# Perceiver block: cross-attention, rotary causal self-attention, top-two routed low-rank experts

A Trainium2 kernel in Tile, and a series of changes to it. Each change is traced through the code, then its result is given.

For each of 16 batches the kernel runs four generators, `score`, `attend`, `inner` and `experts`, and the main loop advances them by `step` so that stages of neighbouring batches interleave. TensorE does the matmuls and the transposes into eight PSUM banks (`ps_tr` 3, `ps_sc` 2, `ps_acc` 3); VectorE and ScalarE empty them into SBUF tiles, and GpSimd takes some elementwise work and the gathers of the expert rows. The prologue multiplies the down and up weights into `w["q"]`, `w["k"]` and `w["v"]`, passing them through `pT` tiles. Every matmul and transpose is wrapped in `tc.keep_in_program_order`, as are the loads issued while `written` is true, so TensorE follows the order of the steps. Other ready work may be reordered, subject to its data and to the slots of each tag.

## The inputs

The reference program's inputs, by name, type and shape:

~~~text
x: float32 [16, 128, 512]
ctx_1024: float32 [16, 2048, 512]
L0_attn_Wq_down: float32 [512, 1024]
L0_attn_Wk_down: float32 [512, 1024]
L0_attn_Wv_down: float32 [512, 1024]
L0_attn_Wq_up_c: float32 [64, 16]
L0_attn_Wq_up_e: float32 [64, 16]
L0_attn_Wk_up_c: float32 [64, 16]
L0_attn_Wk_up_e: float32 [64, 16]
L0_attn_Wv_up: float32 [64, 32]
L0_attn_Wc: float32 [512, 512]
L0_ffn_Wr: float32 [8, 512]
L0_ffn_A: float32 [8, 64, 512]
L0_ffn_Bw: float32 [8, 512, 64]
~~~

## The kernel

This version passes the check below.

~~~python
import math
from contextlib import ExitStack
import numpy as np
import concourse.bass as bass
import concourse.tile as tile
from concourse import bacc, mybir
from concourse._compat import with_exitstack
from concourse.bass_utils import run_bass_kernel_spmd
F32 = mybir.dt.float32
I32 = mybir.dt.int32
U32 = mybir.dt.uint32
AF = mybir.ActivationFunctionType
ALU = mybir.AluOpType
AX = mybir.AxisListType
PSUM = bass.MemoryType.PSUM
P = 128
B, S, V, D = 16, 128, 2048, 512
H, L, DH = 16, 64, 32
DE = DH // 2
E, R = 8, 64
KC = D // P
VC = V // 512
HC = H // 4
TOP = 2
EPS = 1e-5
SCALE = 1.0 / math.sqrt(DH)
NEG = -1e30
C_ID, C_MASK, C_COS, C_SIN, C_BLK = 0, 128, 256, 384, 512
C_ONE, C_TWO, C_ONER, C_TWOR, C_RANK, C_P = 514, 515, 516, 517, 518, 519
C_N = 520
PARTNERS = [i ^ 1 for i in range(DH)]
def constants():
    c = np.zeros((P, C_N), np.float32)
    c[:, C_ID : C_ID + P] = np.eye(P)
    c[:, C_MASK : C_MASK + P] = np.where(np.tril(np.ones((S, S), bool)), 0.0, NEG)
    inv = (1.0 / np.float32(10000.0) ** (np.arange(0, DE, 2, dtype=np.float32) / DE)).astype(np.float32)
    freqs = np.arange(S, dtype=np.float32)[:, None] * inv[None, :]
    emb = np.concatenate((freqs, freqs), axis=-1)
    cos, sin = np.ones((DH, S), np.float32), np.zeros((DH, S), np.float32)
    cos[DE:] = np.cos(emb).T
    sin[DE:] = np.sin(emb).T * np.tile(np.array([-1.0, 1.0], np.float32), DE // 2)[:, None]
    c[:, C_COS : C_COS + S] = np.tile(cos, (4, 1))
    c[:, C_SIN : C_SIN + S] = np.tile(sin, (4, 1))
    c[:, C_BLK : C_BLK + 2] = np.arange(P)[:, None] // 32 % 2 == np.arange(2)[None, :]
    at = np.arange(P)
    c[:, C_ONE], c[:, C_TWO] = at < R, at >= R
    c[:, C_ONER], c[:, C_TWOR] = R * (at < R), R * (at >= R)
    c[:, C_RANK], c[:, C_P] = at % R, at
    return c
@with_exitstack
def perceiver_block(ctx: ExitStack, tc: tile.TileContext, io: dict, out: bass.AP):
    nc = tc.nc
    const = ctx.enter_context(tc.tile_pool(name="const", bufs=1))
    p1 = ctx.enter_context(tc.tile_pool(name="p1", bufs=1))
    p2 = ctx.enter_context(tc.tile_pool(name="p2", bufs=2))
    p3 = ctx.enter_context(tc.tile_pool(name="p3", bufs=3))
    p4 = ctx.enter_context(tc.tile_pool(name="p4", bufs=4))
    p5 = ctx.enter_context(tc.tile_pool(name="p5", bufs=5))
    ps_tr = ctx.enter_context(tc.tile_pool(name="ps_tr", bufs=3, space=PSUM))
    ps_sc = ctx.enter_context(tc.tile_pool(name="ps_sc", bufs=2, space=PSUM))
    ps_acc = ctx.enter_context(tc.tile_pool(name="ps_acc", bufs=3, space=PSUM))
    cst = const.tile([P, C_N], F32, name="cst")
    nc.gpsimd.dma_start(cst, io["consts"])
    ident = cst[:, C_ID : C_ID + P]
    ones = const.tile([P, P], F32, name="ones")
    nc.gpsimd.memset(ones, 1.0)
    mhalf = const.tile([P, 1], F32, name="mhalf")
    nc.gpsimd.memset(mhalf, -0.5)
    def matmul(*args, **kwargs):
        tc.keep_in_program_order(nc.tensor.matmul(*args, **kwargs))
    def transpose(*args):
        tc.keep_in_program_order(nc.tensor.transpose(*args))
    written = True
    def load(*args):
        dma = nc.sync.dma_start(*args)
        if written:
            tc.keep_in_program_order(dma)
    def bank(pool, tag, name):
        return pool.tile([P, 512], F32, tag=tag, name=name)
    def column(at):
        return cst[:, at : at + 1]
    def layernorm(src, name, n=P, tag="h"):
        stats = p2.tile([P, 6], F32, tag="stats", name=f"st_{name}")[:n]
        nc.vector.bn_stats(stats, src)
        mv = p2.tile([P, 2], F32, tag="mv", name=f"mv_{name}")[:n]
        nc.vector.bn_aggr(mv, stats)
        rstd = p2.tile([P, 1], F32, tag="rstd", name=f"rs_{name}")[:n]
        nc.gpsimd.tensor_scalar_add(rstd, mv[:, 1:2], EPS)
        nc.gpsimd.tensor_tensor(rstd, rstd, mhalf[:n], ALU.pow)
        h = (p2 if tag == "h" else p1).tile([P, D], F32, tag=tag, name=f"{tag}_{name}")[:n]
        nc.vector.tensor_scalar(h, src, mv[:, 0:1], rstd, ALU.subtract, ALU.mult)
        return h
    def transposed(src, dst, name, at=(0, 1, 2, 3)):
        tr = bank(ps_tr, "tr", f"tr_{name}")
        for c, i in enumerate(at):
            transpose(tr[:, c * P : (c + 1) * P], src[:, i * P : (i + 1) * P], ident)
        nc.scalar.copy(dst, tr.rearrange("p (c t) -> p c t", c=4))
    def turn(src, at, name):
        t = p5.tile([P, 4, P], F32, tag="pT", name=f"pT_{name}")
        transposed(src, t, f"p_{name}", at)
        return t
    w = {}
    def load_weight(n, tag="ctxT"):
        down[n] = []
        for g in range(2):
            t = p4.tile([P, 4, D], F32, tag=tag, name=f"down_{n}_{g}")
            load(
                t, io[f"W{n}_downT"][g * 512 : (g + 1) * 512].rearrange("(a p) c -> p a c", p=P)
            )
            down[n].append(t)
    up = const.tile([P, 3, DH], F32, name="up")
    down = {}
    def fold_products(i, n, g):
        banks = [bank(ps_acc, "acc", f"fold_{n}_{g}_{j}") for j in range(2)]
        for a in range(4):
            for j, ps in enumerate(banks):
                rows = slice(j * L, (j + 1) * L)
                matmul(
                    ps[a * DH : (a + 1) * DH, :], up[rows, i, :], down[n][g][rows, a, :],
                    start=True, stop=True,
                )
        folded = []
        for j, ps in enumerate(banks):
            t = p5.tile([P, D], F32, tag="pT", name=f"folded_{n}_{g}_{j}")
            (nc.vector.tensor_copy if j else nc.scalar.copy)(t, ps)
            folded.append(t)
        return folded
    def fold_turned(n, g, folded):
        if n not in w:
            w[n] = const.tile([P, KC, D], F32, name=f"w_{n}")
        by_head = w[n].rearrange("p c (g a j e) -> p c g a j e", g=2, a=4, j=2)
        for j, t in enumerate(folded):
            tr = bank(ps_tr, "tr", f"tr_fold_{n}_{g}_{j}")
            for c in range(KC):
                transpose(tr[:, c * P : (c + 1) * P], t[:, c * P : (c + 1) * P], ident)
            (nc.vector.tensor_copy if j else nc.scalar.copy)(
                by_head[:, :, g, :, j, :], tr.rearrange("p (c a e) -> p c a e", c=KC, a=4)
            )
    xs, turned_cts, cts = {}, {}, {}
    scores, firsts, values, lasts, routes = {}, {}, {}, {}, {}
    def load_x(b):
        xs[b] = p3.tile([P, D], F32, tag="x", name=f"x_{b}")
        load(xs[b], io["x"][b])
    def load_turned(b, vs=range(VC)):
        for v in vs:
            t = p4.tile([P, KC, 512], F32, tag="ctxT", name=f"ctxT_{b}_{v}")
            load(t, io["ctxT"][b, v])
            turned_cts.setdefault(b, []).append(t)
    def load_ctx(b, vs=range(VC)):
        for v in vs:
            t = p4.tile([P, 4, D], F32, tag="ctx", name=f"ctx_{b}_{v}")
            load(
                t, io["ctx"][b, v * 512 : (v + 1) * 512].rearrange("(p j) d -> p j d", j=4)
            )
            cts.setdefault(b, []).append(t)
    def score(b):
        h = layernorm(xs[b], f"1_{b}")
        yield
        hT = p2.tile([P, KC, S], F32, tag="hT1", name=f"hT1_{b}")
        transposed(h, hT, f"1_{b}")
        yield
        sc = p2.tile([P, V], F32, tag="sc", name=f"sc_{b}")
        mx = p2.tile([P, VC], F32, tag="mx", name=f"mx_{b}")
        for v, ct in enumerate(turned_cts.pop(b)):
            ps = bank(ps_sc, "sc", f"psc_{b}_{v}")
            for c in range(KC):
                matmul(ps, hT[:, c, :], ct[:, c, :], start=(c == 0), stop=(c == KC - 1))
            nc.vector.tensor_scalar(
                sc[:, v * 512 : (v + 1) * 512], ps, 1.0, None, ALU.mult, ALU.max,
                accum_out=mx[:, v : v + 1],
            )
            if v < VC - 1:
                yield
        nm = p2.tile([P, 1], F32, tag="nm", name=f"nm_{b}")
        nc.vector.tensor_reduce(nm, mx, AX.X, ALU.max, negate=True)
        den = p2.tile([P, 1], F32, tag="den", name=f"den_{b}")
        nc.scalar.activation(sc, sc, AF.Exp, bias=nm, accum_out=den)
        rden = p2.tile([P, 1], F32, tag="rden", name=f"rden_{b}")
        nc.vector.reciprocal(rden, den)
        scores[b] = (sc, rden)
        yield
    def attend(b):
        sc, rden = scores.pop(b)
        acc = bank(ps_acc, "acc", f"av_{b}")
        turned = [turn(sc, range(4 * i, 4 * i + 4), f"{b}_{i}") for i in range(2)]
        yield
        for v, ct in enumerate(cts.pop(b)):
            now = turned.pop(0)
            for j in range(4):
                matmul(
                    acc, now[:, j, :], ct[:, j, :],
                    start=(v == 0 and j == 0), stop=(v == VC - 1 and j == 3),
                )
            if v + 2 < VC:
                turned.append(turn(sc, range(4 * (v + 2), 4 * (v + 2) + 4), f"{b}_{v + 2}"))
            if v < VC - 1:
                yield
        x1 = p2.tile([P, D], F32, tag="x1", name=f"x1_{b}")
        nc.vector.scalar_tensor_tensor(x1, acc, rden, xs.pop(b), ALU.mult, ALU.add)
        firsts[b] = (x1, layernorm(x1, f"2_{b}"))
        yield
    def inner(b):
        x1, h = firsts.pop(b)
        hT = p1.tile([P, KC, S], F32, tag="hT2", name=f"hT2_{b}")
        transposed(h, hT, f"2_{b}")
        yield
        heads_first = {}
        for n in ("q", "k"):
            ps = bank(ps_acc, "acc", f"{n}_{b}")
            for m in range(HC):
                for c in range(KC):
                    matmul(
                        ps[:, m * P : (m + 1) * P], w[n][:, c, m * P : (m + 1) * P], hT[:, c, :],
                        start=(c == 0), stop=(c == KC - 1),
                    )
            partner = p1.tile([P, HC, S], F32, tag=f"{n}P", name=f"{n}P_{b}")
            nc.vector.stream_shuffle(partner.rearrange("p c t -> p (c t)"), ps, PARTNERS)
            t = p1.tile([P, HC, S], F32, tag=f"{n}T", name=f"{n}T_{b}")
            nc.vector.tensor_tensor(
                t, ps.rearrange("p (c t) -> p c t", c=HC),
                cst[:, None, C_COS : C_COS + S].to_broadcast([P, HC, S]), ALU.mult,
            )
            nc.gpsimd.tensor_tensor(
                partner, partner, cst[:, None, C_SIN : C_SIN + S].to_broadcast([P, HC, S]), ALU.mult
            )
            nc.vector.tensor_tensor(t, t, partner, ALU.add)
            heads_first[n] = t
            yield
        qT, kT = heads_first["q"], heads_first["k"]
        vv = p2.tile([P, D], F32, tag="vv", name=f"vv_{b}")
        ps = bank(ps_acc, "acc", f"v_{b}")
        for c in range(KC):
            matmul(ps, hT[:, c, :], w["v"][:, c, :], start=(c == 0), stop=(c == KC - 1))
        nc.scalar.copy(vv, ps)
        values[b] = (x1, vv)
        yield
        att = p1.tile([P, H, S], F32, tag="att", name=f"att_{b}")
        nmx = p2.tile([P, H], F32, tag="nmx", name=f"nmx_{b}")
        sm = p2.tile([P, H], F32, tag="sm", name=f"sm_{b}")
        rsm = p2.tile([P, H], F32, tag="rsm", name=f"rsm_{b}")
        kbs = []
        for c in range(HC):
            kb = p4.tile([P, 2, S], F32, tag="kb", name=f"kb_{b}_{c}")
            nc.vector.tensor_tensor(
                kb,
                kT[:, c : c + 1, :].to_broadcast([P, 2, S]),
                cst[:, C_BLK : C_BLK + 2, None].to_broadcast([P, 2, S]),
                ALU.mult,
            )
            kbs.append(kb)
        pss = [
            bank(pool, tag, f"pss_{b}_{tag}_{half}")
            for pool, tag in ((ps_sc, "sc"), (ps_acc, "acc")) for half in range(2)
        ]
        for c, kb in enumerate(kbs):
            for half in range(2):
                of = slice(half * 2 * DH, (half + 1) * 2 * DH)
                matmul(
                    pss[c // 2 * 2 + half][:, c % 2 * 2 * S : (c % 2 + 1) * 2 * S],
                    qT[of, c, :], kb[of].rearrange("p h t -> p (h t)"),
                    start=True, stop=True,
                )
        for group, ps in enumerate(pss):
            hs = slice(4 * group, 4 * group + 4)
            nc.vector.tensor_tensor(
                att[:, hs, :],
                ps.rearrange("p (h t) -> p h t", h=4),
                cst[:, None, C_MASK : C_MASK + S].to_broadcast([P, 4, S]),
                ALU.add,
            )
            nc.vector.tensor_reduce(nmx[:, hs], att[:, hs, :], AX.X, ALU.max)
            nc.vector.tensor_scalar_mul(nmx[:, hs], nmx[:, hs], -SCALE)
            for i in range(hs.start, hs.stop):
                nc.scalar.activation(
                    att[:, i, :], att[:, i, :], AF.Exp,
                    bias=nmx[:, i : i + 1], scale=SCALE, accum_out=sm[:, i : i + 1],
                )
            nc.vector.reciprocal(rsm[:, hs], sm[:, hs])
            nc.vector.tensor_tensor(
                att[:, hs, :], att[:, hs, :], rsm[:, hs, None].to_broadcast([P, 4, S]), ALU.mult
            )
        yield
        flat = att.rearrange("p h t -> p (h t)")
        def heads(c):
            first = c // 2 * 8 + c % 2 * 2
            return first, first + 1, first + 4, first + 5
        now = [turn(flat, heads(c), f"a_{b}_{c}") for c in range(HC)]
        yield
        acc = bank(ps_acc, "acc", f"y_{b}")
        for c in range(HC):
            for j in range(4):
                at = c * P + j * DH
                matmul(
                    acc[j * DH : (j + 1) * DH, c * P : (c + 1) * P],
                    vv[:, at : at + DH], now[c][:, j, :], start=True, stop=True,
                )
        yT = p1.tile([P, HC, S], F32, tag="yT", name=f"yT_{b}")
        nc.scalar.copy(yT, acc.rearrange("p (c t) -> p c t", c=HC))
        yield
        acc = bank(ps_acc, "acc", f"o_{b}")
        for c in range(HC):
            matmul(acc, yT[:, c, :], w["c"][:, c, :], start=(c == 0), stop=(c == HC - 1))
        x2 = p2.tile([P, D], F32, tag="x2", name=f"x2_{b}")
        nc.vector.tensor_tensor(x2, acc, x1, ALU.add)
        lasts[b] = (x2, layernorm(x2, f"3_{b}"))
        yield
    def small(b, n, tag, dtype=F32):
        return p2.tile([P, n], dtype, tag=f"g_{tag}", name=f"g_{tag}_{b}")
    def shares(b, first):
        share, part = small(b, E * KC, "share"), small(b, E, "part")
        share = share.rearrange("p (e c) -> p e c", e=E)
        nc.vector.tensor_tensor(
            share,
            w["r"].rearrange("p c e -> p e c"),
            first[:, None, :].to_broadcast([P, E, KC]),
            ALU.mult,
        )
        nc.vector.tensor_reduce(part, share, AX.X, ALU.add)
        return part
    def route(b, part):
        lg = bank(ps_tr, "tr", f"lg_{b}")
        matmul(lg[:, :E], ones, part, start=True, stop=True)
        z, top, best = small(b, E, "z"), small(b, 8, "top"), small(b, 8, "best", U32)
        nc.vector.tensor_copy(z, lg[:, :E])
        nc.vector.max(top, z)
        nc.vector.max_index(best, top, z)
        at, row, rows = small(b, TOP, "at"), small(b, 1, "row"), small(b, 1, "rows", I32)
        blocks = small(b, TOP, "blocks", I32)
        nc.vector.tensor_copy(at, best[:, :TOP])
        nc.vector.tensor_scalar(blocks, at, float(P), column(C_P), ALU.mult, ALU.add)
        nc.vector.tensor_scalar(row, at[:, 1:2], column(C_TWOR), column(C_RANK), ALU.mult, ALU.add)
        nc.vector.scalar_tensor_tensor(rows, at[:, 0:1], column(C_ONER), row, ALU.mult, ALU.add)
        each = p1.tile([P, TOP, KC * R], F32, tag="each", name=f"each_{b}")
        for i in range(TOP):
            nc.gpsimd.indirect_dma_start(
                each[:, i, :], None, io["A"],
                bass.IndirectOffsetOnAxis(ap=blocks[:, i : i + 1], axis=0),
            )
        wb = p2.tile([P, D], F32, tag="wb", name=f"wb_{b}")
        nc.gpsimd.indirect_dma_start(
            wb, None, io["BT"], bass.IndirectOffsetOnAxis(ap=rows, axis=0)
        )
        wa = p2.tile([P, KC, TOP, R], F32, tag="wa", name=f"wa_{b}")
        nc.gpsimd.tensor_copy(
            wa.rearrange("p c i r -> p i c r"), each.rearrange("p i (c r) -> p i c r", c=KC)
        )
        wa = wa.rearrange("p c i r -> p c (i r)")
        nm, ex, dn, gate = small(b, 1, "nm"), small(b, 1, "ex"), small(b, 1, "dn"), small(b, 1, "gate")
        nc.vector.tensor_scalar_mul(nm, top[:, 0:1], -1.0)
        nc.scalar.activation(ex, top[:, 1:2], AF.Exp, bias=nm)
        nc.vector.tensor_scalar_add(dn, ex, 1.0)
        nc.vector.reciprocal(dn, dn)
        nc.vector.tensor_scalar(gate, ex, column(C_TWO), column(C_ONE), ALU.mult, ALU.add)
        nc.vector.tensor_scalar(gate, gate, dn, None, ALU.mult)
        routes[b] = (wa, wb, gate)
    def early(b):
        x1, vv = values[b]
        def column_of(row, name):
            tr = bank(ps_tr, "tr", f"tr_{name}")
            for c in range(KC):
                matmul(tr[:, c : c + 1], row[:, c * P : (c + 1) * P], ones[:1, :1], start=True, stop=True)
            return tr[:, :KC]
        column = column_of(vv[:1, :], f"v0_{b}")
        v0 = small(b, KC, "v0")
        nc.vector.tensor_copy(v0, column)
        yield
        acc = bank(ps_acc, "acc", f"o0_{b}")
        for c in range(KC):
            matmul(acc[:1, :], v0[:, c : c + 1], w["c"][:, c, :], start=(c == 0), stop=(c == KC - 1))
        row = p1.tile([1, D], F32, tag="row", name=f"row_{b}")
        nc.vector.tensor_tensor(row, acc[:1, :], x1[:1, :], ALU.add)
        h = layernorm(row, f"row_{b}", 1, "hrow")
        yield
        part = shares(b, column_of(h, f"row_{b}"))
        yield
        route(b, part)
        yield
    def experts(b):
        x2, h = lasts.pop(b)
        res = p2.tile([P, D], F32, tag="res", name=f"res_{b}")
        nc.gpsimd.tensor_tensor(res, x2, h, ALU.add)
        hT = p2.tile([P, KC, S], F32, tag="hT3", name=f"hT3_{b}")
        transposed(h, hT, f"3_{b}")
        yield
        if b not in routes:
            route(b, shares(b, hT[:, :, 0]))
            yield
        wa, wb, gate = routes.pop(b)
        ps = bank(ps_acc, "acc", f"mid_{b}")
        for c in range(KC):
            matmul(ps[:, :S], wa[:, c, :], hT[:, c, :], start=(c == 0), stop=(c == KC - 1))
        mid = p2.tile([P, S], F32, tag="mid", name=f"mid_{b}")
        nc.scalar.activation(mid, ps[:, :S], AF.Copy, scale=gate)
        yield
        o = p2.tile([P, D], F32, tag="o", name=f"out_{b}")
        n = D // 2 if b == B - 1 else D
        for at in range(0, D, n):
            cols = slice(at, at + n)
            ps = bank(ps_acc, "acc", f"ffn_{b}_{at}")
            matmul(ps[:, cols], mid, wb[:, cols], start=True, stop=True)
            nc.vector.tensor_tensor(o[:, cols], ps[:, cols], res[:, cols], ALU.add)
            (nc.sync if b == B - 1 else nc.gpsimd).dma_start(out[b][:, cols], o[:, cols])
        yield
    gens = {}
    def step(kind, b, n=1):
        if not 0 <= b < B:
            return
        if (kind, b) not in gens:
            gens[kind, b] = kind(b)
        for _ in range(n):
            next(gens[kind, b])
    load_x(0)
    load_turned(0, [0])
    load_x(1)
    load_turned(0, [1, 2, 3])
    for v in range(VC):
        load_turned(1, [v])
        load_ctx(0, [v])
    load(up, io["up"])
    step(score, 0, 5)
    step(score, 1, 2)
    step(score, 0)
    step(score, 1, 3)
    load_weight("q")
    load_weight("k")
    step(attend, 0, 2)
    step(score, 1)
    load_weight("v", "ctx")
    step(attend, 0, 3)
    load_x(2)
    step(score, 2)
    load_ctx(1, [0, 1])
    load_turned(2)
    load_ctx(1, [2, 3])
    w["c"] = const.tile([P, KC, D], F32, name="w_c")
    load(w["c"], io["Wc"].rearrange("(c p) n -> p c n", p=P))
    w["r"] = const.tile([P, KC, E], F32, name="w_r")
    load(w["r"], io["WrT"].rearrange("(c p) n -> p c n", p=P))
    halves = [(i, n, g) for i, n in enumerate(("q", "k", "v")) for g in range(2)]
    ready = None
    for i, n, g in halves:
        folded = fold_products(i, n, g)
        if ready:
            fold_turned(*ready)
        ready = (n, g, folded)
    step(inner, 0)
    fold_turned(*ready)
    written = False
    for b in range(B - 2):
        if 2 < b + 2 < B:
            load_turned(b + 2)
        step(inner, b, 2)
        step(experts, b - 1)
        step(score, b + 2)
        step(inner, b)
        step(experts, b - 1)
        step(score, b + 2, 3)
        step(attend, b + 1)
        step(inner, b)
        step(attend, b + 1, 2)
        step(score, b + 2)
        step(attend, b + 1)
        step(inner, b)
        step(attend, b + 1)
        if b + 2 < B:
            load_ctx(b + 2)
        if b + 3 < B:
            load_x(b + 3)
        step(inner, b)
        step(experts, b - 1)
        step(inner, b)
        step(inner, b + 1)
        step(experts, b - 1)
        step(score, b + 3)
    y, z = B - 2, B - 1
    step(inner, y, 2)
    step(experts, y - 1)
    step(inner, y)
    step(experts, y - 1)
    step(attend, z, 5)
    step(inner, y)
    step(experts, y - 1)
    step(inner, z)
    step(experts, y - 1)
    step(inner, z, 3)
    step(inner, y)
    step(early, z)
    step(inner, y)
    step(inner, z)
    step(inner, y)
    step(early, z)
    step(experts, y)
    step(inner, z)
    step(early, z)
    step(experts, y)
    step(inner, z)
    step(early, z)
    step(inner, z)
    step(experts, y, 2)
    step(experts, z, 3)
def up_weights(p):
    up = [np.concatenate((p[f"W{n}_up_c"], p[f"W{n}_up_e"]), axis=1) for n in ("q", "k")]
    up = np.stack(up + [p["Wv_up"]], axis=1)
    return np.concatenate((up, up))
def kernel(**inputs):
    def laid(a):
        return np.ascontiguousarray(a)
    p = {k.removeprefix("L0_attn_").removeprefix("L0_ffn_"): np.asarray(v) for k, v in inputs.items()}
    arrays = {
        "x": laid(p["x"]),
        "ctx": laid(p["ctx_1024"]),
        "ctxT": laid(
            p["ctx_1024"].reshape(B, VC, P, 4, KC, P).transpose(0, 1, 5, 4, 3, 2)
        ).reshape(B, VC, P, KC, 512),
        "Wq_downT": laid(p["Wq_down"].T),
        "Wk_downT": laid(p["Wk_down"].T),
        "Wv_downT": laid(p["Wv_down"].T),
        "up": laid(up_weights(p)),
        "Wc": laid(p["Wc"]),
        "WrT": laid(p["Wr"].T),
        "A": laid(p["A"].reshape(E, R, KC, P).transpose(0, 3, 2, 1)).reshape(E * P, KC * R),
        "BT": laid(p["Bw"].transpose(0, 2, 1).reshape(E * R, D)),
        "consts": constants(),
    }
    nc = bacc.Bacc("TRN2", target_bir_lowering=False, num_devices=1)
    io = {
        n: nc.dram_tensor(f"in_{n}_dram", a.shape, F32, kind="ExternalInput").ap()
        for n, a in arrays.items()
    }
    out = nc.dram_tensor("out_0_dram", (B, S, D), F32, kind="ExternalOutput").ap()
    with tile.TileContext(nc) as tc:
        perceiver_block(tc, io, out)
    r = run_bass_kernel_spmd(nc, [{f"in_{n}_dram": a for n, a in arrays.items()}], core_ids=[0])
    return r.results[0]["out_0_dram"]
~~~

## The check

Each version is built for the chip and then run in the instruction-level simulator with its race detector on. The run must end, and the outputs must be finite and agree with the reference within bounds. A version can fail by a data race (a PSUM bank conflict among them), a semaphore race, a deadlock, NaN or inf, wrong values, a read of memory that it has not written, or a refusal by the build. The simulator fills memory that was never written with NaN and refuses most reads of bytes that still belong to an earlier tile. Tile gives a tile its slot at its first write; tiles of one tag take their slots in the order in which the code first writes them, while other ready work may be reordered; a deadlock over slots is found when the kernel is built.

## Change 1, to the kernel above

~~~diff
--- before.py
+++ after.py
@@ -96,7 +96,7 @@
             transpose(tr[:, c * P : (c + 1) * P], src[:, i * P : (i + 1) * P], ident)
         nc.scalar.copy(dst, tr.rearrange("p (c t) -> p c t", c=4))
     def turn(src, at, name):
-        t = p5.tile([P, 4, P], F32, tag="pT", name=f"pT_{name}")
+        t = p4.tile([P, 4, P], F32, tag="pT", name=f"pT_{name}")
         transposed(src, t, f"p_{name}", at)
         return t
     w = {}
@@ -159,40 +159,63 @@
         hT = p2.tile([P, KC, S], F32, tag="hT1", name=f"hT1_{b}")
         transposed(h, hT, f"1_{b}")
         yield
-        sc = p2.tile([P, V], F32, tag="sc", name=f"sc_{b}")
-        mx = p2.tile([P, VC], F32, tag="mx", name=f"mx_{b}")
+        sc = p2.tile([P, VC, 4, S], F32, tag="sc", name=f"sc_{b}")
+        mx = p1.tile([P, 4, S], F32, tag="mx", name=f"mx_{b}")
         for v, ct in enumerate(turned_cts.pop(b)):
-            ps = bank(ps_sc, "sc", f"psc_{b}_{v}")
-            for c in range(KC):
-                matmul(ps, hT[:, c, :], ct[:, c, :], start=(c == 0), stop=(c == KC - 1))
-            nc.vector.tensor_scalar(
-                sc[:, v * 512 : (v + 1) * 512], ps, 1.0, None, ALU.mult, ALU.max,
-                accum_out=mx[:, v : v + 1],
-            )
+            ps = bank(ps_sc, "sc", f"psc_{b}_{v}").rearrange("p (j t) -> p j t", j=4)
+            for j in range(4):
+                for c in range(KC):
+                    matmul(
+                        ps[:, j, :], ct[:, c, j * P : (j + 1) * P], hT[:, c, :],
+                        start=(c == 0), stop=(c == KC - 1),
+                    )
+            nc.scalar.copy(sc[:, v], ps)
+            if v:
+                nc.vector.tensor_tensor(mx, ps, mx if v > 1 else sc[:, 0], ALU.max)
             if v < VC - 1:
                 yield
+        def halved(t, op):
+            nc.vector.tensor_tensor(t[:, :2], t[:, :2], t[:, 2:], op)
+            nc.vector.tensor_tensor(t[:, 0], t[:, 0], t[:, 1], op)
+            return t[:, 0]
+        most = halved(mx, ALU.max)
+        yield
+        tr = bank(ps_tr, "tr", f"tr_m_{b}")
+        transpose(tr[:, :S], most, ident)
         nm = p2.tile([P, 1], F32, tag="nm", name=f"nm_{b}")
-        nc.vector.tensor_reduce(nm, mx, AX.X, ALU.max, negate=True)
-        den = p2.tile([P, 1], F32, tag="den", name=f"den_{b}")
-        nc.scalar.activation(sc, sc, AF.Exp, bias=nm, accum_out=den)
-        rden = p2.tile([P, 1], F32, tag="rden", name=f"rden_{b}")
-        nc.vector.reciprocal(rden, den)
-        scores[b] = (sc, rden)
+        nc.vector.tensor_reduce(nm, tr[:, :S], AX.X, ALU.max, negate=True)
+        diag = p1.tile([P, S], F32, tag="diag", name=f"diag_{b}")
+        nc.vector.tensor_scalar(diag, ident, nm, None, ALU.mult)
+        yield
+        spread = bank(ps_tr, "tr", f"spread_{b}")
+        matmul(spread[:, :S], ones, diag, start=True, stop=True)
+        for v in range(VC):
+            nc.vector.tensor_tensor(
+                sc[:, v], sc[:, v], spread[:, None, :S].to_broadcast([P, 4, S]), ALU.add
+            )
+            nc.scalar.activation(sc[:, v], sc[:, v], AF.Exp)
+        sums = p1.tile([P, 4, S], F32, tag="sums", name=f"sums_{b}")
+        for v in range(1, VC):
+            nc.vector.tensor_tensor(sums, sc[:, v], sums if v > 1 else sc[:, 0], ALU.add)
+        part = p2.tile([P, S], F32, tag="part", name=f"part_{b}")
+        nc.vector.tensor_tensor(sums[:, :2], sums[:, :2], sums[:, 2:], ALU.add)
+        nc.vector.tensor_tensor(part, sums[:, 0], sums[:, 1], ALU.add)
+        scores[b] = (sc, part)
         yield
     def attend(b):
-        sc, rden = scores.pop(b)
+        sc, part = scores.pop(b)
         acc = bank(ps_acc, "acc", f"av_{b}")
-        turned = [turn(sc, range(4 * i, 4 * i + 4), f"{b}_{i}") for i in range(2)]
-        yield
         for v, ct in enumerate(cts.pop(b)):
-            now = turned.pop(0)
             for j in range(4):
                 matmul(
-                    acc, now[:, j, :], ct[:, j, :],
+                    acc, sc[:, v, j, :], ct[:, j, :],
                     start=(v == 0 and j == 0), stop=(v == VC - 1 and j == 3),
                 )
-            if v + 2 < VC:
-                turned.append(turn(sc, range(4 * (v + 2), 4 * (v + 2) + 4), f"{b}_{v + 2}"))
+            if v == 0:
+                den = bank(ps_tr, "tr", f"den_{b}")
+                matmul(den[:, :1], part, ones[:, :1], start=True, stop=True)
+                rden = p2.tile([P, 1], F32, tag="rden", name=f"rden_{b}")
+                nc.vector.reciprocal(rden, den[:, :1])
             if v < VC - 1:
                 yield
         x1 = p2.tile([P, D], F32, tag="x1", name=f"x1_{b}")
@@ -420,13 +443,21 @@
     step(score, 0, 5)
     step(score, 1, 2)
     step(score, 0)
-    step(score, 1, 3)
+    step(score, 1)
+    step(score, 0)
+    step(score, 1)
+    step(score, 0)
+    step(score, 1)
     load_weight("q")
     load_weight("k")
-    step(attend, 0, 2)
+    step(attend, 0)
+    step(score, 1)
+    step(attend, 0)
     step(score, 1)
     load_weight("v", "ctx")
-    step(attend, 0, 3)
+    step(attend, 0)
+    step(score, 1)
+    step(attend, 0)
     load_x(2)
     step(score, 2)
     load_ctx(1, [0, 1])
@@ -455,12 +486,12 @@
         step(inner, b)
         step(experts, b - 1)
         step(score, b + 2, 3)
-        step(attend, b + 1)
         step(inner, b)
         step(attend, b + 1, 2)
         step(score, b + 2)
         step(attend, b + 1)
         step(inner, b)
+        step(score, b + 2)
         step(attend, b + 1)
         if b + 2 < B:
             load_ctx(b + 2)
@@ -469,6 +500,7 @@
         step(inner, b)
         step(experts, b - 1)
         step(inner, b)
+        step(score, b + 2)
         step(inner, b + 1)
         step(experts, b - 1)
         step(score, b + 3)
@@ -477,8 +509,9 @@
     step(experts, y - 1)
     step(inner, y)
     step(experts, y - 1)
-    step(attend, z, 5)
+    step(attend, z, 2)
     step(inner, y)
+    step(attend, z, 2)
     step(experts, y - 1)
     step(inner, z)
     step(experts, y - 1)
~~~

The change computes the context scores already turned, so `attend` multiplies `sc` directly, puts a wider `mx` in `p1`, adds `sums`, `diag` and `part` for the softmax, and moves the `pT` tile of `turn` to `p4`. Two things are to be checked: whether `mx_1` can take the slot of `mx_0` under the new order of steps, and whether all pools fit in an SBUF partition with `pT` in both `p4` and `p5`.

`mx` has one 2 KiB slot in `p1`. `mx_0` is last read by `transpose(tr[:, :S], most, ident)` in batch 0's seventh `score` step. The first write of `mx_1` is the maximum at `v == 1` in batch 1's fourth step, which the prologue places directly after it. All that releases `mx_0` stands earlier in the code, and `sums_0` has its own tag, so `mx_1` gets the slot.

Per partition, `const` takes 35.1 KiB, mostly four 8 KiB weights, and `p3` takes 6. `p1` grows from 26 to 30.5 KiB with `mx`, `diag` and `sums`; `p2` comes to 59.75. `p4` held 68 KiB of `ctxT`, `ctx` and `kb`, and four `pT` slots of 2 KiB make 76. That is 207.3 KiB. `fold_products` still takes `pT` from `p5`, a separate pool, so five more slots bring 217.3. The Trainium skill's page "SBUF — State Buffer" leaves about 208 KiB usable, so `p5`, the last SBUF pool opened, finds no room.

Verdict: the build refuses it.

Result: the version was refused by the build.

~~~text
ValueError: Not enough space for pool "p5" with 10 kb per partition, max_allocated=0 in MemoryType.SB. There was 0.53125 kb per partition left
  Pool allocated at kernel.py:58
  line 565, in kernel: perceiver_block(tc, io, out)
~~~

## Change 2, to the kernel above

~~~diff
--- before.py
+++ after.py
@@ -96,7 +96,7 @@
             transpose(tr[:, c * P : (c + 1) * P], src[:, i * P : (i + 1) * P], ident)
         nc.scalar.copy(dst, tr.rearrange("p (c t) -> p c t", c=4))
     def turn(src, at, name):
-        t = p5.tile([P, 4, P], F32, tag="pT", name=f"pT_{name}")
+        t = p4.tile([P, 4, P], F32, tag="pT", name=f"pT_{name}")
         transposed(src, t, f"p_{name}", at)
         return t
     w = {}
@@ -159,40 +159,63 @@
         hT = p2.tile([P, KC, S], F32, tag="hT1", name=f"hT1_{b}")
         transposed(h, hT, f"1_{b}")
         yield
-        sc = p2.tile([P, V], F32, tag="sc", name=f"sc_{b}")
-        mx = p2.tile([P, VC], F32, tag="mx", name=f"mx_{b}")
+        sc = p2.tile([P, VC, 4, S], F32, tag="sc", name=f"sc_{b}")
+        mx = p1.tile([P, 4, S], F32, tag="mx", name=f"mx_{b}")
         for v, ct in enumerate(turned_cts.pop(b)):
-            ps = bank(ps_sc, "sc", f"psc_{b}_{v}")
-            for c in range(KC):
-                matmul(ps, hT[:, c, :], ct[:, c, :], start=(c == 0), stop=(c == KC - 1))
-            nc.vector.tensor_scalar(
-                sc[:, v * 512 : (v + 1) * 512], ps, 1.0, None, ALU.mult, ALU.max,
-                accum_out=mx[:, v : v + 1],
-            )
+            ps = bank(ps_sc, "sc", f"psc_{b}_{v}").rearrange("p (j t) -> p j t", j=4)
+            for j in range(4):
+                for c in range(KC):
+                    matmul(
+                        ps[:, j, :], ct[:, c, j * P : (j + 1) * P], hT[:, c, :],
+                        start=(c == 0), stop=(c == KC - 1),
+                    )
+            nc.scalar.copy(sc[:, v], ps)
+            if v:
+                nc.vector.tensor_tensor(mx, ps, mx if v > 1 else sc[:, 0], ALU.max)
             if v < VC - 1:
                 yield
+        def halved(t, op):
+            nc.vector.tensor_tensor(t[:, :2], t[:, :2], t[:, 2:], op)
+            nc.vector.tensor_tensor(t[:, 0], t[:, 0], t[:, 1], op)
+            return t[:, 0]
+        most = halved(mx, ALU.max)
+        yield
+        tr = bank(ps_tr, "tr", f"tr_m_{b}")
+        transpose(tr[:, :S], most, ident)
         nm = p2.tile([P, 1], F32, tag="nm", name=f"nm_{b}")
-        nc.vector.tensor_reduce(nm, mx, AX.X, ALU.max, negate=True)
-        den = p2.tile([P, 1], F32, tag="den", name=f"den_{b}")
-        nc.scalar.activation(sc, sc, AF.Exp, bias=nm, accum_out=den)
-        rden = p2.tile([P, 1], F32, tag="rden", name=f"rden_{b}")
-        nc.vector.reciprocal(rden, den)
-        scores[b] = (sc, rden)
+        nc.vector.tensor_reduce(nm, tr[:, :S], AX.X, ALU.max, negate=True)
+        diag = p1.tile([P, S], F32, tag="diag", name=f"diag_{b}")
+        nc.vector.tensor_scalar(diag, ident, nm, None, ALU.mult)
+        yield
+        spread = bank(ps_tr, "tr", f"spread_{b}")
+        matmul(spread[:, :S], ones, diag, start=True, stop=True)
+        for v in range(VC):
+            nc.vector.tensor_tensor(
+                sc[:, v], sc[:, v], spread[:, None, :S].to_broadcast([P, 4, S]), ALU.add
+            )
+            nc.scalar.activation(sc[:, v], sc[:, v], AF.Exp)
+        sums = p1.tile([P, 4, S], F32, tag="mx", name=f"sums_{b}")
+        for v in range(1, VC):
+            nc.vector.tensor_tensor(sums, sc[:, v], sums if v > 1 else sc[:, 0], ALU.add)
+        part = p2.tile([P, S], F32, tag="part", name=f"part_{b}")
+        nc.vector.tensor_tensor(sums[:, :2], sums[:, :2], sums[:, 2:], ALU.add)
+        nc.vector.tensor_tensor(part, sums[:, 0], sums[:, 1], ALU.add)
+        scores[b] = (sc, part)
         yield
     def attend(b):
-        sc, rden = scores.pop(b)
+        sc, part = scores.pop(b)
         acc = bank(ps_acc, "acc", f"av_{b}")
-        turned = [turn(sc, range(4 * i, 4 * i + 4), f"{b}_{i}") for i in range(2)]
-        yield
         for v, ct in enumerate(cts.pop(b)):
-            now = turned.pop(0)
             for j in range(4):
                 matmul(
-                    acc, now[:, j, :], ct[:, j, :],
+                    acc, sc[:, v, j, :], ct[:, j, :],
                     start=(v == 0 and j == 0), stop=(v == VC - 1 and j == 3),
                 )
-            if v + 2 < VC:
-                turned.append(turn(sc, range(4 * (v + 2), 4 * (v + 2) + 4), f"{b}_{v + 2}"))
+            if v == 0:
+                den = bank(ps_tr, "tr", f"den_{b}")
+                matmul(den[:, :1], part, ones[:, :1], start=True, stop=True)
+                rden = p2.tile([P, 1], F32, tag="rden", name=f"rden_{b}")
+                nc.vector.reciprocal(rden, den[:, :1])
             if v < VC - 1:
                 yield
         x1 = p2.tile([P, D], F32, tag="x1", name=f"x1_{b}")
@@ -420,13 +443,21 @@
     step(score, 0, 5)
     step(score, 1, 2)
     step(score, 0)
-    step(score, 1, 3)
+    step(score, 1)
+    step(score, 0)
+    step(score, 1)
+    step(score, 0)
+    step(score, 1)
     load_weight("q")
     load_weight("k")
-    step(attend, 0, 2)
+    step(attend, 0)
+    step(score, 1)
+    step(attend, 0)
     step(score, 1)
     load_weight("v", "ctx")
-    step(attend, 0, 3)
+    step(attend, 0)
+    step(score, 1)
+    step(attend, 0)
     load_x(2)
     step(score, 2)
     load_ctx(1, [0, 1])
@@ -455,12 +486,12 @@
         step(inner, b)
         step(experts, b - 1)
         step(score, b + 2, 3)
-        step(attend, b + 1)
         step(inner, b)
         step(attend, b + 1, 2)
         step(score, b + 2)
         step(attend, b + 1)
         step(inner, b)
+        step(score, b + 2)
         step(attend, b + 1)
         if b + 2 < B:
             load_ctx(b + 2)
@@ -469,6 +500,7 @@
         step(inner, b)
         step(experts, b - 1)
         step(inner, b)
+        step(score, b + 2)
         step(inner, b + 1)
         step(experts, b - 1)
         step(score, b + 3)
@@ -477,8 +509,9 @@
     step(experts, y - 1)
     step(inner, y)
     step(experts, y - 1)
-    step(attend, z, 5)
+    step(attend, z, 2)
     step(inner, y)
+    step(attend, z, 2)
     step(experts, y - 1)
     step(inner, z)
     step(experts, y - 1)
~~~

The change computes the context scores already turned, lets `sums` share the tag `mx` in `p1`, and moves the `pT` tile of `turn` to `p4`. Two things are to be checked: whether all pools fit in an SBUF partition with `pT` in both `p4` and `p5`, and whether `sums_0` gets the one `mx` slot without waiting on TensorE work queued behind the `den_0` matmul.

Per partition, `const` takes 35.1 KiB and `p3` 6. `p1` takes 28.5 KiB, its former 26 plus one `mx` slot of 2 KiB and `diag`; `p2` comes to 59.75. `p4` rises from 68 to 76 KiB, because `turn` takes four `pT` slots of 2 KiB there. This makes 205.3 KiB. `fold_products` still writes `pT` in `p5`, five slots more, and 215.3 exceeds the roughly 208 KiB that the Trainium skill's page "SBUF — State Buffer" leaves usable. `p5` has no room.

The first writes under tag `mx` come in the order `mx_0`, `mx_1`, `sums_0`, for one slot. `mx_1` is last read by batch 1's transpose of `most`, kept in program order behind the `den_0` matmul. That matmul reads `part_0`, made from `sums_0`, which needs the slot of `mx_1`. This circle is a second fault. The size is met first: pool space is claimed within `perceiver_block`, and slots are scheduled only when `with tile.TileContext(nc) as tc:` is left.

Verdict: the build refuses it.

Result: the version was refused by the build.

~~~text
ValueError: Not enough space for pool "p5" with 10 kb per partition, max_allocated=0 in MemoryType.SB. There was 2.53125 kb per partition left
  Pool allocated at kernel.py:58
  line 565, in kernel: perceiver_block(tc, io, out)
~~~

## Change 3, to the kernel above

~~~diff
--- before.py
+++ after.py
@@ -55,7 +55,6 @@
     p2 = ctx.enter_context(tc.tile_pool(name="p2", bufs=2))
     p3 = ctx.enter_context(tc.tile_pool(name="p3", bufs=3))
     p4 = ctx.enter_context(tc.tile_pool(name="p4", bufs=4))
-    p5 = ctx.enter_context(tc.tile_pool(name="p5", bufs=5))
     ps_tr = ctx.enter_context(tc.tile_pool(name="ps_tr", bufs=3, space=PSUM))
     ps_sc = ctx.enter_context(tc.tile_pool(name="ps_sc", bufs=2, space=PSUM))
     ps_acc = ctx.enter_context(tc.tile_pool(name="ps_acc", bufs=3, space=PSUM))
@@ -96,7 +95,7 @@
             transpose(tr[:, c * P : (c + 1) * P], src[:, i * P : (i + 1) * P], ident)
         nc.scalar.copy(dst, tr.rearrange("p (c t) -> p c t", c=4))
     def turn(src, at, name):
-        t = p5.tile([P, 4, P], F32, tag="pT", name=f"pT_{name}")
+        t = p4.tile([P, 4, P], F32, tag="pT", name=f"pT_{name}")
         transposed(src, t, f"p_{name}", at)
         return t
     w = {}
@@ -121,7 +120,7 @@
                 )
         folded = []
         for j, ps in enumerate(banks):
-            t = p5.tile([P, D], F32, tag="pT", name=f"folded_{n}_{g}_{j}")
+            t = p4.tile([P, D], F32, tag="pT", name=f"folded_{n}_{g}_{j}")
             (nc.vector.tensor_copy if j else nc.scalar.copy)(t, ps)
             folded.append(t)
         return folded
@@ -159,40 +158,63 @@
         hT = p2.tile([P, KC, S], F32, tag="hT1", name=f"hT1_{b}")
         transposed(h, hT, f"1_{b}")
         yield
-        sc = p2.tile([P, V], F32, tag="sc", name=f"sc_{b}")
-        mx = p2.tile([P, VC], F32, tag="mx", name=f"mx_{b}")
+        sc = p2.tile([P, VC, 4, S], F32, tag="sc", name=f"sc_{b}")
+        mx = p1.tile([P, 4, S], F32, tag="mx", name=f"mx_{b}")
         for v, ct in enumerate(turned_cts.pop(b)):
-            ps = bank(ps_sc, "sc", f"psc_{b}_{v}")
-            for c in range(KC):
-                matmul(ps, hT[:, c, :], ct[:, c, :], start=(c == 0), stop=(c == KC - 1))
-            nc.vector.tensor_scalar(
-                sc[:, v * 512 : (v + 1) * 512], ps, 1.0, None, ALU.mult, ALU.max,
-                accum_out=mx[:, v : v + 1],
-            )
+            ps = bank(ps_sc, "sc", f"psc_{b}_{v}").rearrange("p (j t) -> p j t", j=4)
+            for j in range(4):
+                for c in range(KC):
+                    matmul(
+                        ps[:, j, :], ct[:, c, j * P : (j + 1) * P], hT[:, c, :],
+                        start=(c == 0), stop=(c == KC - 1),
+                    )
+            nc.scalar.copy(sc[:, v], ps)
+            if v:
+                nc.vector.tensor_tensor(mx, ps, mx if v > 1 else sc[:, 0], ALU.max)
             if v < VC - 1:
                 yield
+        def halved(t, op):
+            nc.vector.tensor_tensor(t[:, :2], t[:, :2], t[:, 2:], op)
+            nc.vector.tensor_tensor(t[:, 0], t[:, 0], t[:, 1], op)
+            return t[:, 0]
+        most = halved(mx, ALU.max)
+        yield
+        tr = bank(ps_tr, "tr", f"tr_m_{b}")
+        transpose(tr[:, :S], most, ident)
         nm = p2.tile([P, 1], F32, tag="nm", name=f"nm_{b}")
-        nc.vector.tensor_reduce(nm, mx, AX.X, ALU.max, negate=True)
-        den = p2.tile([P, 1], F32, tag="den", name=f"den_{b}")
-        nc.scalar.activation(sc, sc, AF.Exp, bias=nm, accum_out=den)
-        rden = p2.tile([P, 1], F32, tag="rden", name=f"rden_{b}")
-        nc.vector.reciprocal(rden, den)
-        scores[b] = (sc, rden)
+        nc.vector.tensor_reduce(nm, tr[:, :S], AX.X, ALU.max, negate=True)
+        diag = p1.tile([P, S], F32, tag="diag", name=f"diag_{b}")
+        nc.vector.tensor_scalar(diag, ident, nm, None, ALU.mult)
+        yield
+        spread = bank(ps_tr, "tr", f"spread_{b}")
+        matmul(spread[:, :S], ones, diag, start=True, stop=True)
+        for v in range(VC):
+            nc.vector.tensor_tensor(
+                sc[:, v], sc[:, v], spread[:, None, :S].to_broadcast([P, 4, S]), ALU.add
+            )
+            nc.scalar.activation(sc[:, v], sc[:, v], AF.Exp)
+        sums = p1.tile([P, 4, S], F32, tag="mx", name=f"sums_{b}")
+        for v in range(1, VC):
+            nc.vector.tensor_tensor(sums, sc[:, v], sums if v > 1 else sc[:, 0], ALU.add)
+        part = p2.tile([P, S], F32, tag="part", name=f"part_{b}")
+        nc.vector.tensor_tensor(sums[:, :2], sums[:, :2], sums[:, 2:], ALU.add)
+        nc.vector.tensor_tensor(part, sums[:, 0], sums[:, 1], ALU.add)
+        scores[b] = (sc, part)
         yield
     def attend(b):
-        sc, rden = scores.pop(b)
+        sc, part = scores.pop(b)
         acc = bank(ps_acc, "acc", f"av_{b}")
-        turned = [turn(sc, range(4 * i, 4 * i + 4), f"{b}_{i}") for i in range(2)]
-        yield
         for v, ct in enumerate(cts.pop(b)):
-            now = turned.pop(0)
             for j in range(4):
                 matmul(
-                    acc, now[:, j, :], ct[:, j, :],
+                    acc, sc[:, v, j, :], ct[:, j, :],
                     start=(v == 0 and j == 0), stop=(v == VC - 1 and j == 3),
                 )
-            if v + 2 < VC:
-                turned.append(turn(sc, range(4 * (v + 2), 4 * (v + 2) + 4), f"{b}_{v + 2}"))
+            if v == 0:
+                den = bank(ps_tr, "tr", f"den_{b}")
+                matmul(den[:, :1], part, ones[:, :1], start=True, stop=True)
+                rden = p2.tile([P, 1], F32, tag="rden", name=f"rden_{b}")
+                nc.vector.reciprocal(rden, den[:, :1])
             if v < VC - 1:
                 yield
         x1 = p2.tile([P, D], F32, tag="x1", name=f"x1_{b}")
@@ -420,13 +442,21 @@
     step(score, 0, 5)
     step(score, 1, 2)
     step(score, 0)
-    step(score, 1, 3)
+    step(score, 1)
+    step(score, 0)
+    step(score, 1)
+    step(score, 0)
+    step(score, 1)
     load_weight("q")
     load_weight("k")
-    step(attend, 0, 2)
+    step(attend, 0)
+    step(score, 1)
+    step(attend, 0)
     step(score, 1)
     load_weight("v", "ctx")
-    step(attend, 0, 3)
+    step(attend, 0)
+    step(score, 1)
+    step(attend, 0)
     load_x(2)
     step(score, 2)
     load_ctx(1, [0, 1])
@@ -455,12 +485,12 @@
         step(inner, b)
         step(experts, b - 1)
         step(score, b + 2, 3)
-        step(attend, b + 1)
         step(inner, b)
         step(attend, b + 1, 2)
         step(score, b + 2)
         step(attend, b + 1)
         step(inner, b)
+        step(score, b + 2)
         step(attend, b + 1)
         if b + 2 < B:
             load_ctx(b + 2)
@@ -469,6 +499,7 @@
         step(inner, b)
         step(experts, b - 1)
         step(inner, b)
+        step(score, b + 2)
         step(inner, b + 1)
         step(experts, b - 1)
         step(score, b + 3)
@@ -477,8 +508,9 @@
     step(experts, y - 1)
     step(inner, y)
     step(experts, y - 1)
-    step(attend, z, 5)
+    step(attend, z, 2)
     step(inner, y)
+    step(attend, z, 2)
     step(experts, y - 1)
     step(inner, z)
     step(experts, y - 1)
~~~

The change computes the context scores already turned, lets `sums` share the tag `mx` in `p1`, and drops `p5`, so that `turn` and `fold_products` share `pT` in `p4`. Two things are to be checked: whether four `pT` slots suffice for the folded tiles and the turned heads, and whether each tile of tag `mx` is released without needing a tile that takes the slot later.

`fold_products` writes two `pT` tiles per half, and `fold_turned` of the half before follows it, so two ready and two new tiles are the most alive. `attend` no longer calls `turn`, and each `inner` writes four heads in one step and reads them in its next, before another `inner` writes its own. Four slots suffice, and the pools without `p5` add to 205.3 KiB of about 208.

Tag `mx` has one slot, first written in code order by `mx_0`, by `mx_1` in batch 1's fourth `score` step, then by `sums_0` in batch 0's eighth. `mx_1` takes the slot and is last read by the transpose into `tr_m_1`, batch 1's seventh step. The first `step(attend, 0)` stands before that and issues `matmul(den[:, :1], part, ones[:, :1], start=True, stop=True)`.

`keep_in_program_order` puts `tr_m_1` behind `den_0`; `den_0` needs `part_0`, `part_0` needs `sums_0`, and `sums_0` needs the slot that only `tr_m_1` frees. Batch 1's `v == 3` matmuls wait there too, so `ctxT_1_3` keeps its slot from `down_k_1`.

Verdict: it deadlocks.

Result: the version deadlocked.

~~~text
DeadlockException: Deadlock detected!
Tile sums_0_281 (needed by I-282, InstTensorTensor from kernel.py::198) is waiting for a slot of tag 'mx' of pool 'p1' (bufs=1); all of that tag's slots are held by mx_1_227.
Tile down_k_1_313 (needed by I-314, InstDMACopy from kernel.py::74) is waiting for a slot of tag 'ctxT' of pool 'p4' (bufs=4); all of that tag's slots are held by ctxT_1_3_110, down_k_0_311, down_q_0_307, down_q_1_309.
If the tiles on a line above must be live at the same time, raise bufs= for their tag or give some of them another tag.
  line 563, in kernel: with tile.TileContext(nc) as tc:
~~~

## Change 4, to the kernel above

~~~diff
--- before.py
+++ after.py
@@ -159,40 +159,63 @@
         hT = p2.tile([P, KC, S], F32, tag="hT1", name=f"hT1_{b}")
         transposed(h, hT, f"1_{b}")
         yield
-        sc = p2.tile([P, V], F32, tag="sc", name=f"sc_{b}")
-        mx = p2.tile([P, VC], F32, tag="mx", name=f"mx_{b}")
+        sc = p2.tile([P, VC, 4, S], F32, tag="sc", name=f"sc_{b}")
+        mx = p1.tile([P, 4, S], F32, tag="mx", name=f"mx_{b}")
         for v, ct in enumerate(turned_cts.pop(b)):
-            ps = bank(ps_sc, "sc", f"psc_{b}_{v}")
-            for c in range(KC):
-                matmul(ps, hT[:, c, :], ct[:, c, :], start=(c == 0), stop=(c == KC - 1))
-            nc.vector.tensor_scalar(
-                sc[:, v * 512 : (v + 1) * 512], ps, 1.0, None, ALU.mult, ALU.max,
-                accum_out=mx[:, v : v + 1],
-            )
+            ps = bank(ps_sc, "sc", f"psc_{b}_{v}").rearrange("p (j t) -> p j t", j=4)
+            for j in range(4):
+                for c in range(KC):
+                    matmul(
+                        ps[:, j, :], ct[:, c, j * P : (j + 1) * P], hT[:, c, :],
+                        start=(c == 0), stop=(c == KC - 1),
+                    )
+            nc.scalar.copy(sc[:, v], ps)
+            if v:
+                nc.vector.tensor_tensor(mx, ps, mx if v > 1 else sc[:, 0], ALU.max)
             if v < VC - 1:
                 yield
+        def halved(t, op):
+            nc.vector.tensor_tensor(t[:, :2], t[:, :2], t[:, 2:], op)
+            nc.vector.tensor_tensor(t[:, 0], t[:, 0], t[:, 1], op)
+            return t[:, 0]
+        most = halved(mx, ALU.max)
+        yield
+        tr = bank(ps_tr, "tr", f"tr_m_{b}")
+        transpose(tr[:, :S], most, ident)
         nm = p2.tile([P, 1], F32, tag="nm", name=f"nm_{b}")
-        nc.vector.tensor_reduce(nm, mx, AX.X, ALU.max, negate=True)
-        den = p2.tile([P, 1], F32, tag="den", name=f"den_{b}")
-        nc.scalar.activation(sc, sc, AF.Exp, bias=nm, accum_out=den)
-        rden = p2.tile([P, 1], F32, tag="rden", name=f"rden_{b}")
-        nc.vector.reciprocal(rden, den)
-        scores[b] = (sc, rden)
+        nc.vector.tensor_reduce(nm, tr[:, :S], AX.X, ALU.max, negate=True)
+        diag = p1.tile([P, S], F32, tag="diag", name=f"diag_{b}")
+        nc.vector.tensor_scalar(diag, ident, nm, None, ALU.mult)
+        yield
+        spread = bank(ps_tr, "tr", f"spread_{b}")
+        matmul(spread[:, :S], ones, diag, start=True, stop=True)
+        for v in range(VC):
+            nc.vector.tensor_tensor(
+                sc[:, v], sc[:, v], spread[:, None, :S].to_broadcast([P, 4, S]), ALU.add
+            )
+            nc.scalar.activation(sc[:, v], sc[:, v], AF.Exp)
+        sums = p1.tile([P, 4, S], F32, tag="mx", name=f"sums_{b}")
+        for v in range(1, VC):
+            nc.vector.tensor_tensor(sums, sc[:, v], sums if v > 1 else sc[:, 0], ALU.add)
+        part = p2.tile([P, S], F32, tag="part", name=f"part_{b}")
+        nc.vector.tensor_tensor(sums[:, :2], sums[:, :2], sums[:, 2:], ALU.add)
+        nc.vector.tensor_tensor(part, sums[:, 0], sums[:, 1], ALU.add)
+        scores[b] = (sc, part)
         yield
     def attend(b):
-        sc, rden = scores.pop(b)
+        sc, part = scores.pop(b)
         acc = bank(ps_acc, "acc", f"av_{b}")
-        turned = [turn(sc, range(4 * i, 4 * i + 4), f"{b}_{i}") for i in range(2)]
-        yield
         for v, ct in enumerate(cts.pop(b)):
-            now = turned.pop(0)
             for j in range(4):
                 matmul(
-                    acc, now[:, j, :], ct[:, j, :],
+                    acc, sc[:, v, j, :], ct[:, j, :],
                     start=(v == 0 and j == 0), stop=(v == VC - 1 and j == 3),
                 )
-            if v + 2 < VC:
-                turned.append(turn(sc, range(4 * (v + 2), 4 * (v + 2) + 4), f"{b}_{v + 2}"))
+            if v == 0:
+                den = bank(ps_tr, "tr", f"den_{b}")
+                matmul(den[:, :1], part, ones[:, :1], start=True, stop=True)
+                rden = p2.tile([P, 1], F32, tag="rden", name=f"rden_{b}")
+                nc.vector.reciprocal(rden, den[:, :1])
             if v < VC - 1:
                 yield
         x1 = p2.tile([P, D], F32, tag="x1", name=f"x1_{b}")
@@ -420,13 +443,21 @@
     step(score, 0, 5)
     step(score, 1, 2)
     step(score, 0)
-    step(score, 1, 3)
+    step(score, 1)
+    step(score, 0)
+    step(score, 1)
+    step(score, 0)
+    step(score, 1)
     load_weight("q")
     load_weight("k")
-    step(attend, 0, 2)
+    step(attend, 0)
+    step(score, 1)
+    step(attend, 0)
     step(score, 1)
     load_weight("v", "ctx")
-    step(attend, 0, 3)
+    step(attend, 0)
+    step(score, 1)
+    step(attend, 0)
     load_x(2)
     step(score, 2)
     load_ctx(1, [0, 1])
@@ -455,12 +486,12 @@
         step(inner, b)
         step(experts, b - 1)
         step(score, b + 2, 3)
-        step(attend, b + 1)
         step(inner, b)
         step(attend, b + 1, 2)
         step(score, b + 2)
         step(attend, b + 1)
         step(inner, b)
+        step(score, b + 2)
         step(attend, b + 1)
         if b + 2 < B:
             load_ctx(b + 2)
@@ -469,6 +500,7 @@
         step(inner, b)
         step(experts, b - 1)
         step(inner, b)
+        step(score, b + 2)
         step(inner, b + 1)
         step(experts, b - 1)
         step(score, b + 3)
@@ -477,8 +509,9 @@
     step(experts, y - 1)
     step(inner, y)
     step(experts, y - 1)
-    step(attend, z, 5)
+    step(attend, z, 2)
     step(inner, y)
+    step(attend, z, 2)
     step(experts, y - 1)
     step(inner, z)
     step(experts, y - 1)
~~~

The change computes the context scores already turned, so `attend` no longer calls `turn`, and lets `sums` share the tag `mx` in `p1`, while `pT` stays in `p5`. Two things are to be checked: whether the interleaved steps of `score` and `attend` let `mx_1` be released before `part_0` is needed, and whether the added tiles fit in an SBUF partition beside the five `pT` slots.

In the prologue batch 1's fourth `score` step writes `mx_1` first, and batch 0's eighth step, which follows, writes `sums_0` under the same tag with one slot. First writes keep this order, so `sums_0` needs `mx_1` released. `mx_1` is still to be updated by the maxima at `v == 2` and `v == 3`, then halved and read by the transpose into `tr_m_1`, in batch 1's fifth to seventh steps.

Between the fifth and sixth stands `step(attend, 0)`, whose `v == 0` pass issues the `den_0` matmul on `part_0`. TensorE is held to program order, so the `v == 3` matmuls and `tr_m_1` come after `den_0`. `part_0` is the last sum of `sums_0`. Thus `sums_0` waits for `mx_1`, `mx_1` for TensorE work behind `den_0`, `den_0` for `part_0`, and `part_0` for `sums_0`. `ctxT_1_3`, read by those `v == 3` matmuls, likewise blocks `down_k_1`.

The pools take 35.1, 28.5, 59.75, 6, 68 and 10 KiB, 207.3 of about 208, so they fit; the circle over `mx` stops the build.

Verdict: it deadlocks.

Result: the version deadlocked.

~~~text
DeadlockException: Deadlock detected!
Tile sums_0_284 (needed by I-285, InstTensorTensor from kernel.py::199) is waiting for a slot of tag 'mx' of pool 'p1' (bufs=1); all of that tag's slots are held by mx_1_230.
Tile down_k_1_316 (needed by I-317, InstDMACopy from kernel.py::75) is waiting for a slot of tag 'ctxT' of pool 'p4' (bufs=4); all of that tag's slots are held by ctxT_1_3_113, down_k_0_314, down_q_0_310, down_q_1_312.
If the tiles on a line above must be live at the same time, raise bufs= for their tag or give some of them another tag.
  line 564, in kernel: with tile.TileContext(nc) as tc:
~~~

## Change 5, to the kernel above

~~~diff
--- before.py
+++ after.py
@@ -96,7 +96,7 @@
             transpose(tr[:, c * P : (c + 1) * P], src[:, i * P : (i + 1) * P], ident)
         nc.scalar.copy(dst, tr.rearrange("p (c t) -> p c t", c=4))
     def turn(src, at, name):
-        t = p5.tile([P, 4, P], F32, tag="pT", name=f"pT_{name}")
+        t = p4.tile([P, 4, P], F32, tag="pT", name=f"pT_{name}")
         transposed(src, t, f"p_{name}", at)
         return t
     w = {}
~~~

The change takes the `pT` tile of `turn` from `p4` instead of `p5`, while `fold_products` keeps its own `pT` tiles in `p5`. Two things are to be checked: whether the four turned heads of `inner` can get their slots while a turned tile of `attend` is still unread, and whether all pools together fit in an SBUF partition.

In the loop, `inner` turns its four heads just before the last `step(attend, b + 1)`, whose `v == 3` matmuls read `attend`'s fourth turned tile. That tile holds one of four `pT` slots, and three heads take the others. Only the fourth head's `nc.scalar.copy(dst, ...)` must wait. Its transposes write a `tr` bank, of which there are three, emptied by the first three heads' copies. They run, the `v == 3` matmuls follow in TensorE's program order and free the slot. No circle arises here.

Per partition, `const` takes 35.1 KiB, `p1` 26, `p2` 58.9 and `p3` 6. `p4` had four slots each of `ctxT` and `ctx` at 8 KiB and `kb` at 1 KiB, 68 KiB; four `pT` slots of 2 KiB raise it to 76. The sum is 201.9 KiB. `fold_products` keeps `p5` alive with five slots of 2 KiB, giving 211.9. The Trainium skill's page "SBUF — State Buffer" puts the usable space at about 208 KiB, so `p5`, opened after `p4`, cannot be placed.

Verdict: the build refuses it.

Result: the version was refused by the build.

~~~text
ValueError: Not enough space for pool "p5" with 10 kb per partition, max_allocated=0 in MemoryType.SB. There was 5.90625 kb per partition left
  Pool allocated at kernel.py:58
  line 532, in kernel: perceiver_block(tc, io, out)
~~~
